# A change to a kernel

A Trainium2 kernel in raw Bass. Each change is traced through the code before it is run; then its result is given, and at the end why.

## The inputs

From the reference program:

~~~python
kernel_name = 'mk_seq_postln_d1_jaxref_r4_d4c86f'
_drawn_inputs = setup_inputs
def setup_inputs(seed: int=0):
    np.random.seed(seed)
    _w = jnp.asarray
    def _L0_attn_setup():
        import jax, jax.numpy as jnp
        import numpy as np
        B, T, D = (2, 512, 1024)
        H = 32
        HKV = 1
        HD = D // H
        key = jax.random.key(seed)
        ks = jax.random.split(key, 9)
        s = lambda fan_in: 1.0 / np.sqrt(fan_in)
        return {'x': jax.random.normal(ks[0], (B, T, D), dtype=jnp.float32), 'wq_w': jax.random.normal(ks[1], (H * HD, D), dtype=jnp.float32) * s(D), 'wq_b': jax.random.normal(ks[2], (H * HD,), dtype=jnp.float32) * 0.02, 'wk_w': jax.random.normal(ks[3], (HKV * HD, D), dtype=jnp.float32) * s(D), 'wk_b': jax.random.normal(ks[4], (HKV * HD,), dtype=jnp.float32) * 0.02, 'wv_w': jax.random.normal(ks[5], (HKV * HD, D), dtype=jnp.float32) * s(D), 'wv_b': jax.random.normal(ks[6], (HKV * HD,), dtype=jnp.float32) * 0.02, 'wo_w': jax.random.normal(ks[7], (D, H * HD), dtype=jnp.float32) * s(H * HD), 'wo_b': jax.random.normal(ks[8], (D,), dtype=jnp.float32) * 0.02}
    _L0_attn_in = _L0_attn_setup()
    def _L0_ffn_setup():
        import jax, jax.numpy as jnp
        import numpy as np
        FP8_MAX = 448.0
        EPS = 1e-12
        key = jax.random.key(seed)
        kx, kw = jax.random.split(key)
        x = jax.random.normal(kx, (8, 512, 1024), dtype=jnp.float32)
        weight = jax.random.normal(kw, (1024, 1024), dtype=jnp.float32) * 0.02
        return {'x': x, 'weight': weight}
    _L0_ffn_in = _L0_ffn_setup()
    _d = {'L0_attn_x': _L0_attn_in['x'], 'L0_attn_wq_w': _L0_attn_in['wq_w'], 'L0_attn_wq_b': _L0_attn_in['wq_b'], 'L0_attn_wk_w': _L0_attn_in['wk_w'], 'L0_attn_wk_b': _L0_attn_in['wk_b'], 'L0_attn_wv_w': _L0_attn_in['wv_w'], 'L0_attn_wv_b': _L0_attn_in['wv_b'], 'L0_attn_wo_w': _L0_attn_in['wo_w'], 'L0_attn_wo_b': _L0_attn_in['wo_b'], 'L0_ffn_weight': _L0_ffn_in['weight']}
    _x0 = _d['L0_attn_x']
    _d['L0_attn_x'] = jax.random.normal(jax.random.fold_in(jax.random.key(seed), 1), (2, 2048, 1024), dtype=_x0.dtype)
    del _x0
    return _d
def setup_inputs(seed=0):
    import zlib
    import numpy as np
    out = dict(_drawn_inputs(seed))
    spreads = {}
    factors = {'L0_attn_wq_b': 31.818, 'L0_attn_wk_b': 64.0, 'L0_attn_wo_b': 3.015}
    for name, (base, spread) in spreads.items():
        noise = np.random.default_rng([zlib.crc32(name.encode()), seed]).standard_normal(out[name].shape)
        drawn = base * np.exp(spread * noise) if base else spread * noise
        out[name] = jnp.asarray(drawn.astype(out[name].dtype))
    for name, factor in factors.items():
        out[name] = (out[name] * factor).astype(out[name].dtype)
    return out
~~~

## The kernel

This version passes the check below. Parts that the changes do not touch are left out, as marked.

~~~python
from contextlib import ExitStack
import concourse.bass as bass
from concourse import mybir
F32 = mybir.dt.float32
F32R = mybir.dt.float32r
BF16 = mybir.dt.bfloat16
I32 = mybir.dt.int32
ALU = mybir.AluOpType
ACT = mybir.ActivationFunctionType
AX = mybir.AxisListType
RMAX = bass.bass_isa.ReduceOp.max
P = 128
FP8_MAX = 448.0
SCALE_EPS = 1e-12
LN_EPS = 1e-5
EXP_SAFE = 60.0
MASKED = -3.0e38
def build(nc, x_t, x, w_qkv, b_qkv, w_o, b_o, w_f, out, B, T, H):
    D = x.shape[1]
    HD = D // H
    KT = D // P
    NB = 512
    TB = B * T // NB
    JB = T // NB
    QT = NB // P
    TT = T // P
    TILES = B * TT
    HG = P // HD
    G = H // HG
    MT = G + 1
    NH = D // 512
    SR = 3 * HD
    SM = SR + 2
    SCALE = float(HD) ** -0.5
    SAFE_NORMS = (EXP_SAFE / SCALE) ** 2
    SLOTS = QT
    TILES_KEPT = 4
    REPS = HD // HG
    FIXED = 4 + HG
    LN = 8
    LN2 = 6
    assert HG == 4 and NH == 2 and TB == KT and G == 2 * QT and JB % 2 == 0 and TT % 2 == 0 and TILES % 4 == 0
    q_hi_d = nc.dram_tensor("q_hi_d", (TB, H * HD, NB), F32).ap()
    q_lo_d = nc.dram_tensor("q_lo_d", (TB, H * HD, NB), F32).ap()
    max_d = nc.dram_tensor("max_d", (2, TB, H, NB), F32).ap()
    wf_sim_d = nc.dram_tensor("wf_sim_d", (P, KT, D), F32).ap()
    x1_d = nc.dram_tensor("x1_d", (TILES, P, D), F32).ap()
    x_tiles = x.rearrange("(n p) d -> n p d", p=P)
    out_tiles = out.rearrange("(n p) d -> n p d", p=P)
    ctx = ExitStack()
    def sem(name):
        return ctx.enter_context(nc.semaphore(name))
    with ctx:
        def sb(name, shape, dt=F32, stack=ctx):
            return stack.enter_context(nc.sbuf_tensor(name, shape, dt))
        ident = sb("ident", [P, P])
        amax_x = sb("amax_x", [P, TILES])
# ... lines 58 to 65 left out
        moments = sb("moments", [P, 2, 4])
# ... lines 67 to 76 left out
            bias = sb("bias", [P, MT], F32, s)
# ... lines 78 to 92 left out
        with ExitStack() as s:
# ... lines 94 to 100 left out
            s.enter_context(nc.sbuf_tensor("wo_stage_rest", [P, 2 * D - 2 * P], F32))
# ... lines 102 to 114 left out
            res = sb("res", [P, 2, D], F32, s)
            q_st = [t[:].rearrange("p h (c n) -> p (h c) n", n=P) for t in (q_st0, q_st1, q_st2)]
        with ExitStack() as s:
            wf_hi = sb("wf_hi", [P, KT, D], F32R, s)
            s.enter_context(nc.sbuf_tensor("bo_place", [P, D], F32))
            wf_lo = sb("wf_lo", [P, KT, D], F32R, s)
            s.enter_context(nc.sbuf_tensor("res_place", [P, D], F32))
# ... lines 122 to 129 left out
        bank = ctx.enter_context(nc.psum_tensor("bank", [P, 8, 512], F32))
        Y_BANK, DEN_BANK, KV_BANK = 7, 6, 6
# ... lines 132 to 179 left out
        pv_done = sem("pv_done")
        acc_done = sem("acc_done")
        den_done = sem("den_done")
        den_read = sem("den_read")
        spread_done = sem("spread_done")
        pv_moved = sem("pv_moved")
        att_ready = sem("att_ready")
        att_hi_cut = sem("att_hi_cut")
        att_cut = sem("att_cut")
        y_done = sem("y_done")
        y_read = sem("y_read")
        res_in = [sem("res_in0"), sem("res_in1")]
        ln1 = sem("ln1")
        x1_sent = [sem("x1_sent0"), sem("x1_sent1")]
        piece_in = sem("piece_in")
        piece_clip = sem("piece_clip")
        piece_sent = sem("piece_sent")
        wf_in = [sem(f"wf_in{k}") for k in range(KT)]
        scale_steps = sem("scale_steps")
        wf_hi_cut, wf_cut = sem("wf_hi_cut"), sem("wf_cut")
        g_all = sem("g_all")
        x1_in = [sem(f"x1_in{i}") for i in range(4)]
        sim_ready = sem("sim_ready")
        t_done = sem("t_done")
        t_hi = sem("t_hi")
        t_lo = sem("t_lo")
# ... lines 206 to 209 left out
        PAIR = 2 * (TT + 1)
        pairs = [(b, k) for b in range(B) for k in range(TT // 2)]
        tiles = [(b, i) for b, k in pairs for i in (TT - 1 - k, k)]
        groups = []
        for p in range(len(pairs)):
            a, c = 2 * p, 2 * p + 1
            if p < len(pairs) - 1:
                groups += [(a, 0), (c, 0), (a, 1), (c, 1)]
            else:
                groups += [(a, 0), (a, 1), (c, 0), (c, 1)]
        lengths = [tiles[q][1] + 1 for q, u in groups]
        begins = [sum(lengths[:n]) for n in range(len(groups))]
        steps = [(n, t) for n in range(len(groups)) for t in range(lengths[n])]
        STEPS = len(steps)
        SLOTS_OVER = 14
        den_at = []
        for n in range(len(groups)):
            at = begins[n] + lengths[n] + 1
            den_at.append(max(at, den_at[-1] + 4) if n else at)
        group_of_den = {at: n for n, at in enumerate(den_at)}
        group_of_end = {begins[n] + lengths[n] - 1: n for n in range(len(groups))}
        last_group = {q: n for n, (q, u) in enumerate(groups)}
        def places(q):
            p, second = divmod(q, 2)
            if p < len(pairs) - 2:
                names = (21, 24, 29, 30, 32, 37, 38, 40, 42) if second else (4, 7, 12, 13, 15, 20, 21, 23, 25)
                base = (p + 1) * PAIR
            elif p == len(pairs) - 2:
                names = (17, 20, 23, 24, 26, 29, 30, 32, 33) if second else (4, 7, 10, 11, 13, 16, 17, 19, 20)
                base = (p + 1) * PAIR
            else:
                names = (39, 40, 40, 41, 40, 40, 41, 42, 43) if second else (30, 33, 34, 35, 36, 37, 38, 39, 40)
                base = p * PAIR
            return [base + at for at in names]
        def at_place(name):
            return {places(q)[name]: q for q in range(TILES)}
        SPLIT, HALF0, HALF0_END, SUM0, HALF1, HALF1_END, SUM1, SCALE_ROW, LARGEST = range(9)
        split_at, sum0_at, sum1_at = at_place(SPLIT), at_place(SUM0), at_place(SUM1)
        scale_at, largest_at = at_place(SCALE_ROW), at_place(LARGEST)
        fillers = {}
        for q in range(TILES):
            at = places(q)
            for half, first, last in ((0, at[HALF0], at[HALF0_END]), (1, at[HALF1], at[HALF1_END])):
                for place in range(first, last + 1):
                    fillers.setdefault(place, []).append((q, half, place - first, last - first + 1))
        PIECE_EVERY, PIECE_CLIP = 6, 4
        def tile_row(q):
            return tiles[q][0] * TT + tiles[q][1]
        def key_tile(s):
            n, t = steps[s]
            b, i = tiles[groups[n][0]]
            return b * TT + (i if t == 0 else t - 1)
        def attended(n):
            q, u = groups[n]
            return flat(att[:, q % TILES_KEPT, u * HG:(u + 1) * HG])
        def y_bank(q, half):
            return DEN_BANK if q == TILES - 1 and half == 1 else Y_BANK
        def wait_apart(eng, semaphore, value):
            eng.wait_ge(semaphore, value)
            eng.sem_inc(passed, 1)
        def one(ap):
            return ap.rearrange("p a n -> p (a n)")
        def flat(ap):
            return ap.rearrange("p k n -> p (k n)")
        block = ctx.enter_context(nc.Block())
        @block.sync
        def _(sp):
            sp.dma_start(bias[:], b_qkv).then_inc(b_in, 16)
            def load_w(m):
                if m >= 2:
                    sp.wait_ge(w_cut, m - 1)
                sp.dma_start(w_stage[:, m % 2], w_qkv[:, m]).then_inc(w_in[m % 2], 16)
# ... lines 282 to 304 left out
            def part_of(n):
                q, u = groups[n]
                b, i = tiles[q]
                return b * JB + i // QT, slice(u * H // 2, (u + 1) * H // 2), slice(i % QT * P, (i % QT + 1) * P)
            def load_queries(n):
                tb, heads, cols = part_of(n)
                for rows, src in ((0, q_hi_h), (HD, q_lo_h), (2 * HD, q_hi_h)):
                    sp.dma_start(q_st[n % 3][rows:rows + HD].bitcast(F32), src[tb, :, heads, cols]).then_inc(q_in[n % 3], 16)
            def load_maxima(n):
                tb, heads, cols = part_of(n)
                sp.dma_start(q_st[n % 3][SR:SM].bitcast(F32), max_d[:, tb, heads, cols]).then_inc(q_in[n % 3], 16)
# ... lines 316 to 356 left out
            for s in range(STEPS + SLOTS_OVER):
# ... lines 358 to 364 left out
                if k < KT:
                    if place == 0:
                        if k >= 1:
                            sp.wait_ge(piece_sent, 16 * k)
                        sp.dma_start(piece[:], w_f[:, k]).then_inc(piece_in, 16)
                    if place == PIECE_CLIP + 1:
                        sp.wait_ge(piece_clip, 2 * k + 2)
                        sp.dma_start(wf_sim_d[:, k], piece[:]).then_inc(piece_sent, 16)
                if s in split_at:
                    q = split_at[s]
                    if q >= 2:
                        sp.wait_ge(x1_sent[q % 2], 16 * (q // 2))
                        sp.wait_ge(ln1, (q - 1) * LN)
                    sp.dma_start(res[:, q % 2], x_tiles[tile_row(q)]).then_inc(res_in[q % 2], 16)
                if s - 1 in scale_at:
                    q = scale_at[s - 1]
                    sp.wait_ge(ln1, q * LN + LN - 1)
                    sp.dma_start(x1_d[tile_row(q)], res[:, q % 2]).then_inc(x1_sent[q % 2], 16)
            sp.wait_ge(spread_done, len(groups))
            sp.wait_ge(piece_sent, 16 * KT)
            for k in range(KT):
                sp.dma_start(wf[:, k], wf_sim_d[:, k]).then_inc(wf_in[k], 16)
            sp.wait_ge(x1_sent[1], 16 * 4)
            for r in range(4):
                sp.dma_start(x1[:, r], x1_d[r]).then_inc(x1_in[r], 16)
            for i in range(2):
                sp.wait_ge(x1_sent[i], 16 * (TILES // 2))
            with sp.Fori(1, TILES // 4) as i:
                for r in range(4):
                    sp.wait_ge(f_read, i * 4 + r + 1)
                    sp.dma_start(x1[:, r], x1_d[bass.ds(i * 4 + r, 1)].rearrange("a p d -> p (a d)")).then_inc(x1_in[r], 16)
            for i in range(2):
                sp.wait_ge(y_sent[i], 16 * (TILES // 2 + 1))
        @block.gpsimd
        def _(pool):
# ... lines 400 to 420 left out
            nc.gpsimd.affine_select(out=spread[:].rearrange("p c (h d) -> p (c h) d", d=HD), in_=spread[:].rearrange("p c (h d) -> p (c h) d", d=HD),
                                    compare_op=ALU.not_equal, fill=1.0, base=0, pattern=[[-REPS, QT * HG], [0, HD]], channel_multiplier=1).then_inc(fixed, 1)
            def inverse_deviation(moments, done, before):
                wait_apart(pool, done, before + (NH + 1))
                nc.gpsimd.tensor_scalar(moments[:, 1:2], moments[:, 1:2], LN_EPS, None, ALU.add).then_inc(done, 1)
                wait_apart(pool, done, before + (NH + 2))
                nc.gpsimd.tensor_tensor(moments[:, 2:3], moments[:, 1:2], exponent[:], ALU.pow).then_inc(done, 1)
            def shift_of(moments, done, before):
                wait_apart(pool, done, before + (NH + 3))
                nc.gpsimd.tensor_scalar(moments[:, 3:4], moments[:, 0:1], moments[:, 2:3], -1.0, ALU.mult, ALU.mult).then_inc(done, 1)
            def cut_x(i, r):
                tb = i * 2 + r
                wait_apart(pool, qkv_done, tb * MT + MT)
                if r == 1:
                    pool.wait_ge(w_cut, MT)
                for half in range(2):
                    k = slice(half * KT // 2, (half + 1) * KT // 2)
                    u = tb * 2 + half
                    wait_apart(pool, xt_in, u * 16 + 16)
                    nc.gpsimd.tensor_copy(xt_hi[:, r, k], xt_raw[:, k]).then_inc(xt_hi_cut, 1)
                    pool.wait_ge(xt_hi_cut, u + 1)
                    nc.gpsimd.tensor_tensor(xt_lo[r][:, k], xt_raw[:, k], xt_hi[:, r, k].bitcast(F32), ALU.subtract).then_inc(xt_cut, 1)
# ... lines 443 to 457 left out
            nc.gpsimd.memset(share[:].bitcast(F32), 2.0 / P).then_inc(fixed, 1)
            for s in range(STEPS + SLOTS_OVER):
                if s < STEPS and steps[s][1] == 0:
                    for p in range(2):
                        pool.wait_ge(p_done, 2 * s + p + 3)
                        tri = prob[:, s % SLOTS, 2 * p:2 * p + 2].rearrange("p g (a n) -> p (g a) n", n=P)
                        nc.gpsimd.affine_select(out=tri, in_=tri, compare_op=ALU.is_ge, fill=0.0, base=0,
                                                pattern=[[0, 2 * HG], [1, P]], channel_multiplier=-1).then_inc(masked, 1)
                if s in split_at:
                    q = split_at[s]
                    pool.wait_ge(att_hi_cut, q + 1)
                    nc.gpsimd.tensor_tensor(att_lo[:], att[:, q % TILES_KEPT], att_hi[:].bitcast(F32), ALU.subtract).then_inc(att_cut, 1)
                if s in sum1_at:
                    q = sum1_at[s]
                    inverse_deviation(moments[:, q % 2], ln1, q * LN)
                    shift_of(moments[:, q % 2], ln1, q * LN)
            pool.wait_ge(scale_steps, 1)
            nc.gpsimd.partition_all_reduce(small[:, 9:10], small[:, 8:9], P, RMAX).then_inc(g_all, 1)
            pool.wait_ge(scale_steps, 4)
            pool.wait_ge(sim_ready, 2)
            def clip(i, r):
                n = i * 4 + r
                pool.wait_ge(x1_in[r % 4], i * 16 + 16 * (r // 4 + 1))
                wait_apart(pool, t_done, n + 1)
                nc.gpsimd.tensor_scalar(x_sim[:, r % 2], x1[:, r % 4], small[:, 14:15], FP8_MAX, ALU.mult, ALU.min).then_inc(sim_ready, 1)
                wait_apart(pool, sim_ready, n * 2 + 1)
                nc.gpsimd.tensor_scalar(x_sim[:, r % 2], x_sim[:, r % 2], -FP8_MAX, None, ALU.max).then_inc(sim_ready, 1)
            clip(0, 1)
            with pool.Fori(0, TILES // 4 - 1) as i:
# ... lines 487 to 495 left out
        def _(act):
# ... lines 497 to 513 left out
            def send(tb, m):
                act.wait_ge(lo_cut, tb * G + (m + 3))
                rows = slice(m * P, (m + 1) * P)
                act.dma_start(q_hi_d[bass.ds(tb, 1), rows].rearrange("a p n -> p (a n)"), part_hi[:, m % 2].bitcast(F32)).then_inc(part_sent[m % 2], 16)
                act.dma_start(q_lo_d[bass.ds(tb, 1), rows].rearrange("a p n -> p (a n)"), part_lo[:, m % 2].bitcast(F32)).then_inc(part_sent[m % 2], 16)
            def add_bias(tb, m, at):
                act.wait_ge(qkv_done, tb * MT + (at + 1 + 2 * MT))
                if m == G:
                    nc.scalar.activation(one(kv[:, bass.ds(tb, 1)]), bank[:, KV_BANK], ACT.Identity, bias=bias[:, m:m + 1]).then_inc(raw_ready, 1)
                else:
                    u = tb * G + m
                    act.wait_ge(lo_cut, u + 1)
                    nc.scalar.activation(raw[:, m % 2], bank[:, m % 2], ACT.Identity, bias=bias[:, m:m + 1]).then_inc(raw_ready, 1)
                    act.wait_ge(norm_done, u + 1)
                    nc.scalar.activation(sq[:, m % 2], bank[:, m % 2], ACT.Square, bias=bias[:, m:m + 1]).then_inc(sq_ready, 1)
            with act.Fori(0, TB - 1) as tb:
                for m in range(MT):
# ... lines 531 to 533 left out
            def square_keys(tb):
                act.wait_ge(centred, tb // JB + 1)
                if tb >= 2:
                    act.wait_ge(k_norm_done, tb - 1)
                nc.scalar.activation(k_square[0:HD, tb % 2], kv[0:HD, tb], ACT.Square).then_inc(k_sq, 1)
            def upper_wo(k):
                act.wait_ge(wo_in[k % 4], 16 * (k // 4 + 1))
                nc.scalar.activation(wo_hi[:, k], wo_stage[:, k % 4], ACT.Copy).then_inc(wo_hi_cut, 1)
# ... lines 542 to 554 left out
            with act.If(needed == 1):
                act.sem_inc(m_sent, 32 * JB)
                with act.Fori(0, B) as b:
                    with act.Fori(0, H) as h:
                        act.wait_ge(m_lo_cut, b * H + h + 2)
                        for c, part in ((0, max_hi), (1, max_lo)):
                            for j in range(JB):
                                act.dma_start(max_d[c].rearrange("t h (q p) -> (t h) q p", p=P)[bass.ds(b * (JB * H) + j * H + h, 1)].rearrange("a q p -> (a q) p"),
                                              part[j * QT:(j + 1) * QT].bitcast(F32)).then_inc(m_sent, 16)
            act.wait_ge(bo_in, 16)
            nc.scalar.activation(bo_parts[:], piece[:], ACT.Copy).then_inc(bo_cut, 1)
            for s in range(STEPS + SLOTS_OVER):
                if s < STEPS:
                    act.wait_ge(pv_done, s + 1)
                    act.wait_ge(acc_done, s + 1)
                    for p in range(2):
                        act.wait_ge(s_done, 2 * s + p + 2)
                        nc.scalar.activation(prob[:, s % SLOTS, 2 * p:2 * p + 2], bank[:, 2 * p:2 * p + 2], ACT.Exp, scale=SCALE).then_inc(p_done, 1)
                if s - 2 in group_of_end:
                    n = group_of_end[s - 2]
                    q = groups[n][0]
                    if n == 0:
                        for sent in part_sent:
                            act.wait_ge(sent, 32 * (TB * G // 2 + 1))
                    act.wait_ge(pv_done, s - 1 + SLOTS)
                    if q >= TILES_KEPT:
                        act.wait_ge(att_cut, q - TILES_KEPT + 1)
                    nc.scalar.activation(attended(n), bank[:, 4 + n % 2], ACT.Copy).then_inc(pv_moved, 1)
                if s in split_at:
                    q = split_at[s]
                    act.wait_ge(att_ready, last_group[q] + 3)
                    act.wait_ge(y_done, 2 * q)
                    nc.scalar.activation(att_hi[:], att[:, q % TILES_KEPT], ACT.Copy).then_inc(att_hi_cut, 1)
                if s in scale_at:
                    q = scale_at[s]
                    act.wait_ge(ln1, q * LN + LN - 2)
                    nc.scalar.activation(res[:, q % 2], res[:, q % 2], ACT.Identity, bias=moments[:, q % 2, 3:4], scale=moments[:, q % 2, 2:3]).then_inc(ln1, 1)
            act.wait_ge(y_done, 2 * TILES)
            for k in range(KT):
                act.wait_ge(wf_in[k], 16)
                nc.scalar.activation(wf_hi[:, k], wf[:, k], ACT.Copy).then_inc(wf_hi_cut, 1)
            def upper(r, n):
                act.wait_ge(t_done, n + 3)
                act.wait_ge(f_done, n + 1)
                nc.scalar.activation(xs_hi[:, r % 2].rearrange("p k n -> p (k n)"),
                                     bank[:, 2 * (r % 2):2 * (r % 2) + 2].rearrange("p k n -> p (k n)"), ACT.Copy).then_inc(t_hi, 1)
            def store(r, n):
                act.wait_ge(ln2, n * LN2 + 6)
                act.dma_start(out_tiles[bass.ds(n, 1)].rearrange("a p d -> p (a d)"), y2[:, r % 2]).then_inc(y_sent[r % 2], 16)
# ... lines 604 to 614 left out
        def _(dve):
            def moments_of(z, stats, moments, done, before):
                for h in range(NH):
                    nc.vector.bn_stats(stats[:, h], z[:, h * 512:(h + 1) * 512]).then_inc(done, 1)
                wait_apart(dve, done, before + NH)
                nc.vector.bn_aggr(moments[:, 0:2], stats[:]).then_inc(done, 1)
            def normalise(z, moments, done, before):
                dve.wait_ge(done, before + (NH + 3))
                nc.vector.tensor_scalar(z, z, moments[:, 0:1], moments[:, 2:3], ALU.subtract, ALU.mult).then_inc(done, 1)
            dve.sem_inc(wf_tile_read, 1)
            dve.sem_inc(norm_read, 2)
# ... lines 626 to 630 left out
            def lower_x(half):
                k = slice(half * KT // 2, (half + 1) * KT // 2)
                dve.wait_ge(xt_hi_cut, half + 1)
                nc.vector.tensor_tensor(xt_lo[0][:, k], xt_raw[:, k], xt_hi[:, 0, k].bitcast(F32), ALU.subtract).then_inc(xt_cut, 1)
# ... lines 635 to 642 left out
            def norm(tb, m):
                dve.wait_ge(norm_done, tb * G + (m + 3))
                nc.vector.reduce_max(norms[:, bass.ds(tb, 1), m:m + 1].rearrange("p a b -> p (a b)"), bank[:, 2 + m % 2], AX.X).then_inc(norm_read, 1)
            def cut_queries(tb, m, at):
                u = tb * G + m
                dve.wait_ge(raw_ready, tb * MT + (at + 3))
                dve.wait_ge(part_sent[m % 2], tb * (16 * G) + 32 * (m // 2 + 1))
                nc.vector.tensor_copy(part_hi[:, m % 2], raw[:, m % 2]).then_inc(hi_cut, 1)
                dve.wait_ge(hi_cut, u + 1)
                nc.vector.tensor_tensor(part_lo[:, m % 2], raw[:, m % 2], part_hi[:, m % 2].bitcast(F32), ALU.subtract).then_inc(lo_cut, 1)
                if m >= 1:
                    norm(tb, m - 1)
                if m == 1:
                    dve.wait_ge(wf_tile_in, tb * 16 + 16)
                    nc.vector.tensor_reduce(amax_w[:, bass.ds(tb, 1)], wf_tile[:], AX.X, ALU.max, apply_absolute_value=True).then_inc(wf_tile_read, 1)
            def sum_keys(tb, at):
                dve.wait_ge(raw_ready, tb * MT + (at + 3))
                nc.vector.reduce_sum(centre_part[0:SR, bass.ds(tb, 1)], one(kv[0:SR, bass.ds(tb, 1)]), AX.X).then_inc(k_summed, 1)
            with dve.Fori(0, TB - 1) as tb:
                for m in range(G):
# ... lines 663 to 665 left out
            def centre_keys(b):
                keys = kv[0:SR, b * JB:(b + 1) * JB]
                dve.wait_ge(k_summed, TB + 2 * b)
                nc.vector.reduce_sum(centre[0:SR, b:b + 1], centre_part[0:SR, b * JB:(b + 1) * JB], AX.X).then_inc(k_summed, 1)
                dve.wait_ge(k_summed, TB + 2 * b + 1)
                nc.vector.tensor_scalar(centre[0:SR, b:b + 1], centre[0:SR, b:b + 1], 1.0 / T, None, ALU.mult).then_inc(k_summed, 1)
                dve.wait_ge(k_summed, TB + 2 * b + 2)
                nc.vector.tensor_scalar(keys, keys, centre[0:SR, b:b + 1], None, ALU.subtract).then_inc(centred, 1)
            def lower_keys(pair):
                blocks = slice(2 * pair, 2 * pair + 2)
                dve.wait_ge(k_hi_cut, pair + 1)
                nc.vector.tensor_tensor(keys[2 * HD:SR, blocks], kv[2 * HD:SR, blocks], keys[2 * HD:SR, blocks].bitcast(F32), ALU.subtract).then_inc(k_lo_cut, 1)
            def key_norm(tb):
                dve.wait_ge(k_norm_done, tb + 1)
                nc.vector.reduce_max(norms[:, tb, G:MT], bank[:, 6 + tb % 2], AX.X).then_inc(k_norm_read, 1)
            def lower_wo(k):
                dve.wait_ge(wo_hi_cut, k + 1)
                nc.vector.tensor_tensor(wo_lo[:, k], wo_stage[:, k % 4], wo_hi[:, k].bitcast(F32), ALU.subtract).then_inc(wo_cut, 1)
# ... lines 684 to 703 left out
            dve.wait_ge(bound_steps, 1)
            nc.vector.tensor_reduce(small[:, 0:1], norms[:, :, 0:G], AX.XY, ALU.max).then_inc(bound_steps, 1)
            nc.vector.tensor_reduce(small[0:HD, 1:2], one(norms[0:HD, :, G:MT]), AX.X, ALU.max).then_inc(bound_steps, 1)
            nc.vector.tensor_reduce(small[:, 2:3], amax_w[:], AX.X, ALU.max).then_inc(bound_steps, 1)
            dve.wait_ge(bound_all, 1)
            nc.vector.tensor_tensor(small[:, 6:7], small[:, 3:4], small[:, 4:5], ALU.mult).then_inc(bound_steps, 1)
            dve.wait_ge(bound_steps, 5)
            nc.vector.tensor_scalar(flag[:], small[:, 6:7], SAFE_NORMS, None, ALU.is_gt).then_inc(flag_ready, 1)
            nc.vector.tensor_scalar(small[:, 13:14], small[:, 5:6], SCALE_EPS, None, ALU.max).then_inc(bound_steps, 1)
            dve.wait_ge(bound_steps, 6)
            nc.vector.reciprocal(small[:, 17:18], small[:, 13:14]).then_inc(bound_steps, 1)
# ... lines 715 to 720 left out
            with dve.If(needed == 1):
# ... lines 722 to 724 left out
                with dve.Fori(0, B) as b:
                    with dve.Fori(0, H) as h:
                        n = b * H + h
                        for q in range(TT):
                            scores = bank[:, 4 * (q % 2):4 * (q % 2) + 4].rearrange("p a n -> p (a n)")[:, 0:(q + 1) * P]
                            dve.wait_ge(m_s_done, n * TT + (q + 1))
                            nc.vector.reduce_max(row_max[:, q:q + 1], scores, AX.X).then_inc(m_s_read, 1)
                        dve.wait_ge(m_turned, n + 3)
                        dve.wait_ge(m_sent, n * (32 * JB) + 32 * JB)
                        nc.vector.tensor_copy(max_hi[:], bank[0:TT, 0, 0:P]).then_inc(m_hi_cut, 1)
                        dve.wait_ge(m_hi_cut, n + 1)
                        nc.vector.tensor_tensor(max_lo[:], bank[0:TT, 0, 0:P], max_hi[:].bitcast(F32), ALU.subtract).then_inc(m_lo_cut, 1)
            def invert(n):
                dve.wait_ge(den_done, n + 3)
                nc.vector.reciprocal(r_den[:], bank[:, DEN_BANK, 0:P]).then_inc(den_read, 1)
            def normalise_group(n):
                dve.wait_ge(spread_done, n + 1)
                dve.wait_ge(pv_moved, n + 3)
                nc.vector.tensor_tensor(attended(n), attended(n), bank[:, DEN_BANK], ALU.mult).then_inc(att_ready, 1)
            def add_residual(q, half):
                cols = slice(half * 512, (half + 1) * 512)
                dve.wait_ge(y_done, 2 * q + half + 1)
                dve.wait_ge(res_in[q % 2], 16 * (q // 2 + 1))
                nc.vector.tensor_tensor(res[:, q % 2, cols], bank[:, y_bank(q, half)], res[:, q % 2, cols], ALU.add).then_inc(y_read, 1)
            dve.wait_ge(bo_cut, 1)
            nc.vector.tensor_tensor(bo_parts[P // 2:P], piece[P // 2:P], bo_parts[P // 2:P].bitcast(F32), ALU.subtract).then_inc(bo_cut, 1)
            for s in range(STEPS + SLOTS_OVER):
                if s < STEPS:
# ... lines 753 to 755 left out
                        dve.wait_ge(den_done, n + 1)
                    if t == 0 and lengths[n] == 1:
                        dve.wait_ge(masked, 2 * n + 2)
                        nc.vector.tensor_copy(acc[:, n % 2], new).then_inc(acc_done, 1)
                    elif t == 1:
                        dve.wait_ge(masked, 2 * n + 2)
                        dve.wait_ge(p_done, 2 * s + 4)
                        nc.vector.tensor_tensor(acc[:, n % 2], prob[:, (s - 1) % SLOTS], new, ALU.add).then_inc(acc_done, 2)
                    elif t > 1:
                        dve.wait_ge(p_done, 2 * s + 4)
                        dve.wait_ge(acc_done, s + SLOTS)
                        nc.vector.tensor_tensor(acc[:, n % 2], acc[:, n % 2], new, ALU.add).then_inc(acc_done, 1)
                if s - 1 in group_of_den:
                    invert(group_of_den[s - 1])
                if s - 3 in group_of_den:
                    normalise_group(group_of_den[s - 3])
                k, place = divmod(s, PIECE_EVERY)
                if k < KT and place == PIECE_CLIP:
                    dve.wait_ge(piece_in, 16 * (k + 1))
                    nc.vector.tensor_scalar(piece[:], piece[:], small[:, 15:16], FP8_MAX, ALU.mult, ALU.min).then_inc(piece_clip, 1)
                    dve.wait_ge(piece_clip, 2 * k + 1)
                    nc.vector.tensor_scalar(piece[:], piece[:], -FP8_MAX, None, ALU.max).then_inc(piece_clip, 1)
                if s in sum0_at:
                    add_residual(sum0_at[s], 0)
                if s in sum1_at:
                    q = sum1_at[s]
                    add_residual(q, 1)
                    dve.wait_ge(y_read, 2 * q + 2)
                    moments_of(res[:, q % 2], stats[:, q % 2], moments[:, q % 2], ln1, q * LN)
                if s in largest_at:
                    q = largest_at[s]
                    dve.wait_ge(ln1, q * LN + LN - 1)
                    nc.vector.tensor_reduce(amax_x[:, q:q + 1], res[:, q % 2], AX.X, ALU.max, apply_absolute_value=True).then_inc(ln1, 1)
            dve.wait_ge(ln1, LN * TILES)
            nc.vector.tensor_reduce(small[:, 8:9], amax_x[:], AX.X, ALU.max).then_inc(scale_steps, 1)
            dve.wait_ge(g_all, 1)
            nc.vector.tensor_scalar(small[:, 12:13], small[:, 9:10], SCALE_EPS, None, ALU.max).then_inc(scale_steps, 1)
            dve.wait_ge(scale_steps, 2)
            nc.vector.reciprocal(small[:, 16:17], small[:, 12:13]).then_inc(scale_steps, 1)
            dve.wait_ge(scale_steps, 3)
            nc.vector.tensor_scalar(small[:, 14:15], small[:, 16:17], FP8_MAX, None, ALU.mult).then_inc(scale_steps, 1)
            dve.wait_ge(scale_steps, 4)
            dve.wait_ge(x1_in[0], 16)
            nc.vector.tensor_scalar(x_sim[:, 0], x1[:, 0], small[:, 14:15], FP8_MAX, ALU.mult, ALU.min).then_inc(sim_ready, 1)
            dve.wait_ge(sim_ready, 1)
            nc.vector.tensor_scalar(x_sim[:, 0], x_sim[:, 0], -FP8_MAX, None, ALU.max).then_inc(sim_ready, 1)
            nc.vector.tensor_tensor(small[:, 18:19], small[:, 14:15], small[:, 15:16], ALU.mult).then_inc(scale_steps, 1)
            dve.wait_ge(scale_steps, 5)
            nc.vector.reciprocal(small[:, 19:20], small[:, 18:19]).then_inc(scale_steps, 1)
            def lower_wf(k):
                dve.wait_ge(wf_hi_cut, k + 1)
                nc.vector.tensor_tensor(wf_lo[:, k], wf[:, k], wf_hi[:, k].bitcast(F32), ALU.subtract).then_inc(wf_cut, 1)
            def lower(r, n):
                dve.wait_ge(t_hi, n + 1)
                dve.wait_ge(f_done, n + 1)
                nc.vector.tensor_tensor(xs_lo[:, r % 2].rearrange("p k n -> p (k n)"),
                                        bank[:, 2 * (r % 2):2 * (r % 2) + 2].rearrange("p k n -> p (k n)"),
                                        xs_hi[:, r % 2].rearrange("p k n -> p (k n)").bitcast(F32), ALU.subtract).then_inc(t_lo, 1)
            def finish(i, r, n):
                s = r % 2
                z = y2[:, s]
                dve.wait_ge(f_done, n + 3)
                dve.wait_ge(y_sent[s], i * 32 + 16 * (r // 2 + 1))
                nc.vector.scalar_tensor_tensor(out=z, in0=bank[:, 4 + 2 * s:4 + 2 * s + NH].rearrange("p a n -> p (a n)"), scalar=small[:, 19:20],
                                               in1=x1[:, r], op0=ALU.mult, op1=ALU.add).then_inc(f_read, 1)
                dve.wait_ge(f_read, n + 5)
                moments_of(z, stats2[:, s], moments2[:, s], ln2, n * LN2)
                normalise(z, moments2[:, s], ln2, n * LN2)
# ... lines 824 to 838 left out
        def _(pe):
            THREE = ((0, 0), (1, 0), (0, 1))
# ... lines 841 to 848 left out
            def norm(tb, m):
                pe.wait_ge(sq_ready, tb * G + (m + 3))
                pe.wait_ge(norm_read, tb * G + (m + 1))
                nc.tensor.matmul(bank[:, 2 + m % 2], head_sum[:], sq[:, m % 2], start=True, stop=True).then_inc(norm_done, 1)
            def project(tb, r, m):
                pe.wait_ge(w_cut, m + 1)
# ... lines 855 to 859 left out
                for k in range(KT):
                    if k % (KT // 2) == 0:
                        pe.wait_ge(xt_cut, tb * 2 + (2 + k // (KT // 2) + 1))
                    for a, c in THREE:
                        last = nc.tensor.matmul(dst, (w_hi, w_lo)[a][:, m, k], (xt_hi[:, r], xt_lo[r])[c][:, k],
                                                start=(k == 0 and a == c == 0), stop=(k == KT - 1 and c == 1))
                last.then_inc(qkv_done, 1)
            def project_block(tb, r):
                for m in range(MT):
                    project(tb, r, m)
                    if m >= 1:
                        norm(tb, m - 1)
# ... lines 872 to 875 left out
            def turn_values():
                pe.wait_ge(raw_ready, (TB - 1) * MT + 3)
                for tt in range(TILES):
                    tb, q = tt // QT, tt % QT
                    last = nc.tensor.transpose(bank[:, 4 + tt // (TILES // 2), tt % (TILES // 2) * HD:(tt % (TILES // 2) + 1) * HD],
                                               kv[SR:P, tb, q * P:(q + 1) * P], ident[SR:P, SR:P])
                last.then_inc(v_turned, 1)
            def key_norm(tb):
                pe.wait_ge(k_sq, tb + 1)
                if tb >= 2:
                    pe.wait_ge(k_norm_read, tb - 1)
                nc.tensor.matmul(bank[:, 6 + tb % 2], head_sum[0:HD, :], k_square[0:HD, tb % 2], start=True, stop=True).then_inc(k_norm_done, 1)
# ... lines 888 to 900 left out
            with pe.If(needed == 1):
                pe.sem_inc(m_turned, 2)
                with pe.Fori(0, B) as b:
                    with pe.Fori(0, H // 2) as hp:
                        for r in range(2):
                            n = b * H + r + hp * 2
                            pe.wait_ge(m_q_in[r], b * (48 * H // 2) + hp * 48 + 48)
                            for q in range(TT):
# ... lines 909 to 912 left out
                                for c in range(q // 4 + 1):
# ... lines 914 to 917 left out
                                    if own:
                                        last = nc.tensor.matmul(dst[:, width - P:width], ident_bf[:], mask_bf[:], start=False, stop=True)
                                last.then_inc(m_s_done, 1)
                            pe.wait_ge(m_s_read, n * TT + (TT + 2))
                            nc.tensor.transpose(bank[0:TT, 0, 0:P], row_max[:], ident[:]).then_inc(m_turned, 1)
            pe.wait_ge(fixed, FIXED + 1)
            pe.wait_ge(k_lo_cut, TB // 2)
            pe.wait_ge(v_copied, 1)
            def half_projection(q, half, part, parts):
                todo = [(k, a, c) for k in range(KT) for a, c in THREE]
                cols = slice(half * 512, (half + 1) * 512)
                dst = bank[:, y_bank(q, half)]
                if part == 0:
                    pe.wait_ge(wo_cut, KT)
                    pe.wait_ge(bo_cut, 2)
                    pe.wait_ge(att_cut, q + 1)
                    if y_bank(q, half) == Y_BANK:
                        pe.wait_ge(y_read, 2 * q + half)
                    else:
                        pe.wait_ge(att_ready, len(groups) + 2)
                    nc.tensor.matmul(dst, share[:], bo_parts[:, cols], start=True, stop=False, skip_group_check=True)
                for at in range(len(todo) * part // parts, len(todo) * (part + 1) // parts):
                    k, a, c = todo[at]
                    last = nc.tensor.matmul(dst, (att_hi, att_lo)[a][:, k], (wo_hi, wo_lo)[c][:, k, cols],
                                            start=False, stop=(at == len(todo) - 1), skip_group_check=True)
                if part == parts - 1:
                    last.then_inc(y_done, 1)
            def scores(s):
                n, t = steps[s]
                if t == 0:
                    pe.wait_ge(q_in[n % 3], 64 * (n // 3 + 1))
                queries = q_st[n % 3].rearrange("p (a g) n -> p a g n", g=HG)
                k = key_tile(s)
                for p in range(2):
                    pe.wait_ge(p_done, 2 * s + p + 1)
                    for g in (2 * p, 2 * p + 1):
                        last = nc.tensor.matmul(bank[:, g].rearrange("p (a n) -> p a n", n=P), keys[:, k // QT, k % QT * P:(k % QT + 1) * P], queries[:, :, g], start=True, stop=True)
                    last.then_inc(s_done, 1)
            def weigh_values(s):
                n, t = steps[s]
                if t == 0:
                    pe.wait_ge(pv_moved, n + 1)
                    pe.wait_ge(masked, 2 * n + 2)
                pe.wait_ge(p_done, 2 * s + 4)
                k = key_tile(s)
                for g in range(HG):
                    last = nc.tensor.matmul(bank[g * HD:(g + 1) * HD, 4 + n % 2], v_t[:, k // QT, k % QT], prob[:, s % SLOTS, g],
                                            start=(t == 0), stop=(t == lengths[n] - 1), skip_group_check=True)
                last.then_inc(pv_done, 1)
            def denominators(n):
                pe.wait_ge(att_ready, n + 2)
                pe.wait_ge(acc_done, begins[n] + lengths[n] + SLOTS)
                for g in range(HG):
                    for c in range(QT):
                        last = nc.tensor.matmul(bank[c * HD:(c + 1) * HD, DEN_BANK, 0:P], head_col[:, g], acc[:, n % 2, g, c * P:(c + 1) * P],
                                                start=(g == 0), stop=(g == HG - 1), skip_group_check=True)
                last.then_inc(den_done, 1)
            def spread_out(n):
                pe.wait_ge(den_read, n + 1)
                for c in range(QT):
                    last = nc.tensor.matmul(bank[:, DEN_BANK, c * P:(c + 1) * P], spread[:, c], r_den[:], start=True, stop=True)
                last.then_inc(spread_done, 1)
            for s in range(-1, STEPS + SLOTS_OVER):
                if s + 1 < STEPS:
                    scores(s + 1)
                if 1 <= s <= STEPS:
                    weigh_values(s - 1)
                if s in group_of_den:
                    denominators(group_of_den[s])
                if s - 3 in group_of_den:
                    spread_out(group_of_den[s - 3])
                for q, half, part, parts in fillers.get(s, []):
                    half_projection(q, half, part, parts)
            def turn(r, n):
                pe.wait_ge(sim_ready, n * 2 + 2)
                pe.wait_ge(t_lo, n + 1)
                for k in range(KT):
                    last = nc.tensor.transpose(bank[:, 2 * (r % 2) + k // 4, (k % 4) * P:(k % 4 + 1) * P], x_sim[:, r % 2, k * P:(k + 1) * P], ident[:])
                last.then_inc(t_done, 1)
            def product(r, n):
                pe.wait_ge(t_lo, n + 3)
                pe.wait_ge(f_read, n + 3)
                for h in range(NH):
                    cols = slice(h * 512, (h + 1) * 512)
                    for k in range(KT):
                        pe.wait_ge(wf_cut, k + 1)
                        for a, c in THREE:
                            last = nc.tensor.matmul(bank[:, 4 + 2 * (r % 2) + h], (xs_hi, xs_lo)[a][:, r % 2, k], (wf_hi, wf_lo)[c][:, k, cols],
                                                    start=(k == 0 and a == c == 0), stop=(k == KT - 1 and c == 1))
                last.then_inc(f_done, 1)
            pe.wait_ge(y_read, 2 * TILES)
            turn(0, 0)
            with pe.Fori(0, TILES // 4 - 1) as i:
# ... lines 1011 to 1019 left out
HEADS = 32
def kernel(L0_attn_x, L0_attn_wq_w, L0_attn_wq_b, L0_attn_wk_w, L0_attn_wk_b, L0_attn_wv_w, L0_attn_wv_b,
# ... lines 1022 to 1026 left out
    B, T, D = x.shape
    kt = D // P
    def by_partition(w):
        return np.ascontiguousarray(w.reshape(kt, P, -1).transpose(1, 0, 2))
# ... lines 1031 to 1044 left out
    aps = {n: nc.dram_tensor(n, a.shape, mybir.dt.from_np(a.dtype), kind="ExternalInput").ap() for n, a in arrays.items()}
    out = nc.dram_tensor("out", (B * T, D), F32, kind="ExternalOutput").ap()
# ... lines 1047 to 1050 left out
~~~

## The check

Each version is built for the chip and then run in the instruction-level simulator with its race detector on. The run must end, and the outputs must be finite and agree with the reference within bounds. A version can fail by a data race, a semaphore race, a deadlock, NaN or inf, wrong values, a read of memory that it has not written, or a refusal by the build. The simulator fills memory that was never written with NaN and refuses most reads of bytes that still belong to an earlier tile. The race detector takes semaphore waits and drains, with what follows from them, as order. Queue order serves between TensorE's matmuls and transposes, except in the row-tile case below; on another engine it does not order a compute instruction's write after an earlier compute instruction's read, whatever the distance. It also counts as data races, when nothing orders them, two engines on one PSUM bank and 32-partition quadrant, reads included; two matmuls from different row tiles of one tiling mode into one bank and quadrant; and two Pool instructions in which different Q7 cores both read or both write the same 16 partitions, the cores being counted from each operand's start partition. A wait on an engine's compute instruction covers its earlier compute instructions. Most reads of SBUF or PSUM bytes last written under another tensor's name are refused, padding included.

## Change 1, to the kernel above

~~~diff
--- before.py
+++ after.py
@@ -37,7 +37,7 @@
     TILES_KEPT = 4
     REPS = HD // HG
     FIXED = 4 + HG
-    LN = 8
+    LN = 6
     LN2 = 6
     assert HG == 4 and NH == 2 and TB == KT and G == 2 * QT and JB % 2 == 0 and TT % 2 == 0 and TILES % 4 == 0
     q_hi_d = nc.dram_tensor("q_hi_d", (TB, H * HD, NB), F32).ap()
@@ -190,6 +190,8 @@
         y_read = sem("y_read")
         res_in = [sem("res_in0"), sem("res_in1")]
         ln1 = sem("ln1")
+        scaled = sem("scaled")
+        measured = sem("measured")
         x1_sent = [sem("x1_sent0"), sem("x1_sent1")]
         piece_in = sem("piece_in")
         piece_clip = sem("piece_clip")
@@ -221,37 +223,41 @@
         begins = [sum(lengths[:n]) for n in range(len(groups))]
         steps = [(n, t) for n in range(len(groups)) for t in range(lengths[n])]
         STEPS = len(steps)
-        SLOTS_OVER = 14
+        BATCHES = STEPS // 2
+        BATCHES_OVER = 5
+        SLOTS_OVER = 2 * BATCHES_OVER
         den_at = []
         for n in range(len(groups)):
-            at = begins[n] + lengths[n] + 1
-            den_at.append(max(at, den_at[-1] + 4) if n else at)
+            at = (begins[n] + lengths[n] + 2) // 2
+            den_at.append(max(at, den_at[-1] + 2) if n else at)
         group_of_den = {at: n for n, at in enumerate(den_at)}
-        group_of_end = {begins[n] + lengths[n] - 1: n for n in range(len(groups))}
+        moved_at = {}
+        for n in range(len(groups)):
+            moved_at.setdefault((begins[n] + lengths[n] - 1) // 2 * 2 + 3, []).append(n)
         last_group = {q: n for n, (q, u) in enumerate(groups)}
         def places(q):
             p, second = divmod(q, 2)
             if p < len(pairs) - 2:
-                names = (21, 24, 29, 30, 32, 37, 38, 40, 42) if second else (4, 7, 12, 13, 15, 20, 21, 23, 25)
+                names = (21, 24, 30, 30, 32, 38, 38, 39, 44, 45) if second else (4, 6, 12, 12, 14, 20, 20, 22, 27, 28)
                 base = (p + 1) * PAIR
             elif p == len(pairs) - 2:
-                names = (17, 20, 23, 24, 26, 29, 30, 32, 33) if second else (4, 7, 10, 11, 13, 16, 17, 19, 20)
+                names = (17, 20, 24, 24, 26, 30, 30, 31, 34, 35) if second else (4, 6, 10, 10, 12, 16, 16, 18, 22, 23)
                 base = (p + 1) * PAIR
             else:
-                names = (39, 40, 40, 41, 40, 40, 41, 42, 43) if second else (30, 33, 34, 35, 36, 37, 38, 39, 40)
+                names = (39, 40, 40, 40, 40, 40, 40, 40, 41, 42) if second else (31, 34, 34, 34, 36, 36, 36, 37, 40, 41)
                 base = p * PAIR
             return [base + at for at in names]
         def at_place(name):
             return {places(q)[name]: q for q in range(TILES)}
-        SPLIT, HALF0, HALF0_END, SUM0, HALF1, HALF1_END, SUM1, SCALE_ROW, LARGEST = range(9)
-        split_at, sum0_at, sum1_at = at_place(SPLIT), at_place(SUM0), at_place(SUM1)
+        SPLIT, HALF0, HALF0_END, SUM0, HALF1, HALF1_END, SUM1, DEVIATION, SCALE_ROW, LARGEST = range(10)
+        split_at, sum0_at, sum1_at, deviation_at = at_place(SPLIT), at_place(SUM0), at_place(SUM1), at_place(DEVIATION)
         scale_at, largest_at = at_place(SCALE_ROW), at_place(LARGEST)
         fillers = {}
         for q in range(TILES):
             at = places(q)
             for half, first, last in ((0, at[HALF0], at[HALF0_END]), (1, at[HALF1], at[HALF1_END])):
-                for place in range(first, last + 1):
-                    fillers.setdefault(place, []).append((q, half, place - first, last - first + 1))
+                for place in range(first // 2, last // 2 + 1):
+                    fillers.setdefault(place, []).append((q, half, place - first // 2, (last - first) // 2 + 1))
         PIECE_EVERY, PIECE_CLIP = 6, 4
         def tile_row(q):
             return tiles[q][0] * TT + tiles[q][1]
@@ -374,11 +380,11 @@
                     q = split_at[s]
                     if q >= 2:
                         sp.wait_ge(x1_sent[q % 2], 16 * (q // 2))
-                        sp.wait_ge(ln1, (q - 1) * LN)
+                        sp.wait_ge(measured, q - 1)
                     sp.dma_start(res[:, q % 2], x_tiles[tile_row(q)]).then_inc(res_in[q % 2], 16)
                 if s - 1 in scale_at:
                     q = scale_at[s - 1]
-                    sp.wait_ge(ln1, q * LN + LN - 1)
+                    sp.wait_ge(scaled, q + 1)
                     sp.dma_start(x1_d[tile_row(q)], res[:, q % 2]).then_inc(x1_sent[q % 2], 16)
             sp.wait_ge(spread_done, len(groups))
             sp.wait_ge(piece_sent, 16 * KT)
@@ -467,8 +473,8 @@
                     q = split_at[s]
                     pool.wait_ge(att_hi_cut, q + 1)
                     nc.gpsimd.tensor_tensor(att_lo[:], att[:, q % TILES_KEPT], att_hi[:].bitcast(F32), ALU.subtract).then_inc(att_cut, 1)
-                if s in sum1_at:
-                    q = sum1_at[s]
+                if s in deviation_at:
+                    q = deviation_at[s]
                     inverse_deviation(moments[:, q % 2], ln1, q * LN)
                     shift_of(moments[:, q % 2], ln1, q * LN)
             pool.wait_ge(scale_steps, 1)
@@ -570,13 +576,12 @@
                     for p in range(2):
                         act.wait_ge(s_done, 2 * s + p + 2)
                         nc.scalar.activation(prob[:, s % SLOTS, 2 * p:2 * p + 2], bank[:, 2 * p:2 * p + 2], ACT.Exp, scale=SCALE).then_inc(p_done, 1)
-                if s - 2 in group_of_end:
-                    n = group_of_end[s - 2]
+                for n in moved_at.get(s, []):
                     q = groups[n][0]
                     if n == 0:
                         for sent in part_sent:
                             act.wait_ge(sent, 32 * (TB * G // 2 + 1))
-                    act.wait_ge(pv_done, s - 1 + SLOTS)
+                    act.wait_ge(pv_done, begins[n] + lengths[n] + SLOTS)
                     if q >= TILES_KEPT:
                         act.wait_ge(att_cut, q - TILES_KEPT + 1)
                     nc.scalar.activation(attended(n), bank[:, 4 + n % 2], ACT.Copy).then_inc(pv_moved, 1)
@@ -587,8 +592,8 @@
                     nc.scalar.activation(att_hi[:], att[:, q % TILES_KEPT], ACT.Copy).then_inc(att_hi_cut, 1)
                 if s in scale_at:
                     q = scale_at[s]
-                    act.wait_ge(ln1, q * LN + LN - 2)
-                    nc.scalar.activation(res[:, q % 2], res[:, q % 2], ACT.Identity, bias=moments[:, q % 2, 3:4], scale=moments[:, q % 2, 2:3]).then_inc(ln1, 1)
+                    act.wait_ge(ln1, q * LN + LN)
+                    nc.scalar.activation(res[:, q % 2], res[:, q % 2], ACT.Identity, bias=moments[:, q % 2, 3:4], scale=moments[:, q % 2, 2:3]).then_inc(scaled, 1)
             act.wait_ge(y_done, 2 * TILES)
             for k in range(KT):
                 act.wait_ge(wf_in[k], 16)
@@ -765,10 +770,10 @@
                         dve.wait_ge(p_done, 2 * s + 4)
                         dve.wait_ge(acc_done, s + SLOTS)
                         nc.vector.tensor_tensor(acc[:, n % 2], acc[:, n % 2], new, ALU.add).then_inc(acc_done, 1)
-                if s - 1 in group_of_den:
-                    invert(group_of_den[s - 1])
-                if s - 3 in group_of_den:
-                    normalise_group(group_of_den[s - 3])
+                if s % 2 == 0 and s // 2 in group_of_den:
+                    invert(group_of_den[s // 2])
+                if s % 2 == 0 and s // 2 - 1 in group_of_den:
+                    normalise_group(group_of_den[s // 2 - 1])
                 k, place = divmod(s, PIECE_EVERY)
                 if k < KT and place == PIECE_CLIP:
                     dve.wait_ge(piece_in, 16 * (k + 1))
@@ -784,9 +789,9 @@
                     moments_of(res[:, q % 2], stats[:, q % 2], moments[:, q % 2], ln1, q * LN)
                 if s in largest_at:
                     q = largest_at[s]
-                    dve.wait_ge(ln1, q * LN + LN - 1)
-                    nc.vector.tensor_reduce(amax_x[:, q:q + 1], res[:, q % 2], AX.X, ALU.max, apply_absolute_value=True).then_inc(ln1, 1)
-            dve.wait_ge(ln1, LN * TILES)
+                    dve.wait_ge(scaled, q + 1)
+                    nc.vector.tensor_reduce(amax_x[:, q:q + 1], res[:, q % 2], AX.X, ALU.max, apply_absolute_value=True).then_inc(measured, 1)
+            dve.wait_ge(measured, TILES)
             nc.vector.tensor_reduce(small[:, 8:9], amax_x[:], AX.X, ALU.max).then_inc(scale_steps, 1)
             dve.wait_ge(g_all, 1)
             nc.vector.tensor_scalar(small[:, 12:13], small[:, 9:10], SCALE_EPS, None, ALU.max).then_inc(scale_steps, 1)
@@ -977,17 +982,24 @@
                 for c in range(QT):
                     last = nc.tensor.matmul(bank[:, DEN_BANK, c * P:(c + 1) * P], spread[:, c], r_den[:], start=True, stop=True)
                 last.then_inc(spread_done, 1)
-            for s in range(-1, STEPS + SLOTS_OVER):
-                if s + 1 < STEPS:
-                    scores(s + 1)
-                if 1 <= s <= STEPS:
-                    weigh_values(s - 1)
-                if s in group_of_den:
-                    denominators(group_of_den[s])
-                if s - 3 in group_of_den:
-                    spread_out(group_of_den[s - 3])
-                for q, half, part, parts in fillers.get(s, []):
+            def between(u):
+                if u in group_of_den:
+                    denominators(group_of_den[u])
+                if u - 1 in group_of_den:
+                    spread_out(group_of_den[u - 1])
+                for q, half, part, parts in fillers.get(u, []):
                     half_projection(q, half, part, parts)
+            for u in range(BATCHES):
+                scores(2 * u)
+                between(u)
+                scores(2 * u + 1)
+                if u >= 1:
+                    weigh_values(2 * u - 2)
+                    weigh_values(2 * u - 1)
+            weigh_values(STEPS - 2)
+            weigh_values(STEPS - 1)
+            for u in range(BATCHES, BATCHES + BATCHES_OVER):
+                between(u)
             def turn(r, n):
                 pe.wait_ge(sim_ready, n * 2 + 2)
                 pe.wait_ge(t_lo, n + 1)
~~~

### Trace

1. Hunks in order.
   - `LN` goes 8 to 6; `scaled` and `measured` are new semaphores.
   - `den_at` now counts batches of two steps; `moved_at` replaces `group_of_end`; `SLOTS_OVER` becomes 10; `places` gains `DEVIATION`; fillers are keyed by batch.
   - SP waits on `measured` and `scaled` instead of `ln1`.
   - Pool's deviation work moves from `sum1_at` to `deviation_at`.
   - ACT moves bank `4 + n % 2` from `moved_at` and increments `scaled`.
   - DVE inverts and normalises at even `s`, and increments `measured`.
   - PE runs two scores, then two weighings, per batch, with `between(u)` in the middle.

2. Constants. TT=16, TILES=32, 64 groups, PAIR=34, STEPS=544, BATCHES=272. Pair k has lengths 16-k, k+1, 16-k, k+1; the last pair has 9, 9, 8, 8. All bases are even, so filler batches line up. The DVE, ACT, Pool and SP loops run to s=553; `between` runs to u=276.

3. `ln1` arithmetic. `moments_of` adds 3 (two `bn_stats`, one `bn_aggr`), `inverse_deviation` waits for 3 and 4 and adds 2, and `shift_of` waits for 5 and adds 1. That is 6 = LN. ACT waits `q * LN + LN`, the shift itself. `scaled` is raised only by ACT and `measured` only by DVE, so q+1, q-1 and TILES count correctly.

4. Can DVE's `ln1` increments for tile q+1 mix with Pool's for q? Normally `largest_at` of q, which waits `scaled` q+1, precedes `sum1_at` of q+1: relative slots 28 before 38, 45 (11 of the next pair) before 20, and 35 before 36. The last pair differs: q=30 has LARGEST at 41, and q=31 has SUM1 at 40, so DVE issues `bn_stats` for 31 earlier than that wait. The first `add_residual(31, 0)` waits `y_done` 63; PE's half waits `att_cut` 32; Pool raises that at SPLIT 39, after its deviation work for 30 at 37. The check lets a wait on an engine's compute instruction cover its earlier compute instructions, so `shift_of` for 30 is ordered before `bn_stats` for 31. The line `pe.wait_ge(att_cut, q + 1)` closes the suspicion.

5. Buffers `res`, `moments` and `stats`, by parity. SP reloads `res[q % 2]` after `x1_sent` and `measured` q-1, which covers tile q-2. `largest_at` for 29 is at 35, before SUM1 of 31. ACT's in-place scaling follows the Pool chain, which follows `bn_aggr` and thus the `bn_stats` reads; DVE's maximum and SP's store both wait `scaled`. No unordered reuse appears. SP's last store is at relative 42, inside the limit 43.

6. PE against ACT. Batch u issues scores 2u, between, scores 2u+1, weighings 2u-2 and 2u-1. Exp s needs `pv_done` s+1; the counters start at 4, as the other waits imply, so weighing s-4 is needed. Exp 2u+1 needs weighing 2u-3, in batch u-1; exp 2u needs 2u-4, also there. Weighing 2u-1 needs exp 2u-1, and scores 2u had already waited for it. At the start nothing is weighed in batch 0. At the end 542 and 543 are weighed after the loop; exp 543 needs 539, in batch 270. There is no cycle in this part.

7. Moves. With x=end-1 and v=x//2, the move sits at s=2v+3, after exp 2v+3. Weighing x belongs to batch v+1, after scores 2v+3, and exp 2v+3 needs only weighing 2v-1. The tightest reuse is k=0: group 0 ends at 16, group 2 begins at 17. Weighing 15 is in batch 8, the move at s=17, and weighing 17 in batch 9 waits `pv_moved` 3. Scores 17 are issued in batch 8, so ACT can arrive. Groups 2 and 3 share s=35; the list holds both, in order. The new wait `begins[n] + lengths[n] + SLOTS` names exactly the last weighing of the group. The last move is at 545, before normalising at 548.

8. Denominators. For k=0 the batches are 9, 11, 17, 19; for k=1 they are 25, 27, 34, 36; the last pair has relative 5, 10, 14, 18. `denominators` needs the accumulator of step end-1, which is at most 2u-2, whose scores precede batch u. `invert` at s=2u follows acc 2u, whose scores precede `between(u)`. `spread_out` in batch u+1 waits that inversion, and `normalise_group` at 2u+2 follows. The gap of two batches lets the next `att_ready` be met.

9. Could DVE stop on the partly printed `den_done` wait before a normalisation that PE needs? Group n begins at least at end[n-2]+1, and 2u for the denominators of n-2 is at most end+2, so the block is at 2u-1 or later; the preceding normalisation is at 2u-2 or earlier. The delayed short groups, such as batch 11, are reused much later (step 33). No cycle. `DEN_BANK` sharing stays guarded by `den_read` and `att_ready`, and `r_den` by `den_done`, which follows the earlier spread on PE.

10. Fillers. An ordinary first tile has halves in batches 3–6 and 7–10, with sums at 12 and 20, after acc of the same even step; PE has already issued scores 12 and 20. Half 1 waits `y_read`, met by the sum at 12. The second tile's split at 21 needs the first tile's half 1 from batch 10, before scores 21. Its own half 1 ends in next-pair batch 2, matching the next split at 4. Pair 14 repeats this at 16/17 and 30/31.

11. The tail. Tile 30 has one part each in relative batches 17 and 18. Tile 31 has both in batch 20, half 0 on `Y_BANK` and half 1 on `DEN_BANK`, the latter after `att_ready` 66 from normalisation at 38. The split at 39 precedes batch 20 and waits `y_done` 62, from batch 18. The deviation at 40, scaling at 41 and maximum at 42 all advance. Pool's `masked` work is finished by then.

12. PSUM pairs. Banks 0–3 are still handed over by `p_done`, 4 and 5 by `pv_moved`, 7 by `y_read`. The PSUM page says two engines on one bank and quadrant collide even at different addresses; each handover here covers the whole bank.

13. Unseen lines. SP's query loads (358–364) and the head of DVE's accumulation are left out; whether they name `group_of_end` or depend on the old order is not shown. The printed lines show no conflict, and PE's scores wait on `q_in` for the loads of `q_st`.

14. Weighing. Slots, counts and buffers all close. The riskiest place is tile 31's `bn_stats` on `ln1` before the maximum of tile 30, closed by `pe.wait_ge(att_cut, q + 1)`. The forecast is a pass, with residual risk in the omitted loader.

Verdict before the run: it passes the check (chance of passing: 85 in 100).

### Result

The version passed the check. It also gave the right result on a Trainium2 chip.

## Why change 1 passed

A near version failed with a semaphore race:

~~~text
SemaphoreRace: DVE (I-8616) increments semaphore 173:ln1 from 247 to 248 and is not ordered after SP (I-717)'s wait for it >= 247, which can be met by Activation (I-5670) (incremented it to 247) and also by this update: on hardware the wait may pass after either.
~~~

From that version to this one:

~~~diff
--- before.py
+++ after.py
@@ -38,5 +38,5 @@
     REPS = HD // HG
     FIXED = 4 + HG
-    LN = 8
+    LN = 6
     LN2 = 6
     assert HG == 4 and NH == 2 and TB == KT and G == 2 * QT and JB % 2 == 0 and TT % 2 == 0 and TILES % 4 == 0
@@ -191,4 +191,6 @@
         res_in = [sem("res_in0"), sem("res_in1")]
         ln1 = sem("ln1")
+        scaled = sem("scaled")
+        measured = sem("measured")
         x1_sent = [sem("x1_sent0"), sem("x1_sent1")]
         piece_in = sem("piece_in")
@@ -379,9 +381,9 @@
                     if q >= 2:
                         sp.wait_ge(x1_sent[q % 2], 16 * (q // 2))
-                        sp.wait_ge(ln1, (q - 1) * LN)
+                        sp.wait_ge(measured, q - 1)
                     sp.dma_start(res[:, q % 2], x_tiles[tile_row(q)]).then_inc(res_in[q % 2], 16)
                 if s - 1 in scale_at:
                     q = scale_at[s - 1]
-                    sp.wait_ge(ln1, q * LN + LN - 1)
+                    sp.wait_ge(scaled, q + 1)
                     sp.dma_start(x1_d[tile_row(q)], res[:, q % 2]).then_inc(x1_sent[q % 2], 16)
             sp.wait_ge(spread_done, len(groups))
@@ -591,6 +593,6 @@
                 if s in scale_at:
                     q = scale_at[s]
-                    act.wait_ge(ln1, q * LN + LN - 2)
-                    nc.scalar.activation(res[:, q % 2], res[:, q % 2], ACT.Identity, bias=moments[:, q % 2, 3:4], scale=moments[:, q % 2, 2:3]).then_inc(ln1, 1)
+                    act.wait_ge(ln1, q * LN + LN)
+                    nc.scalar.activation(res[:, q % 2], res[:, q % 2], ACT.Identity, bias=moments[:, q % 2, 3:4], scale=moments[:, q % 2, 2:3]).then_inc(scaled, 1)
             act.wait_ge(y_done, 2 * TILES)
             for k in range(KT):
@@ -788,7 +790,7 @@
                 if s in largest_at:
                     q = largest_at[s]
-                    dve.wait_ge(ln1, q * LN + LN - 1)
-                    nc.vector.tensor_reduce(amax_x[:, q:q + 1], res[:, q % 2], AX.X, ALU.max, apply_absolute_value=True).then_inc(ln1, 1)
-            dve.wait_ge(ln1, LN * TILES)
+                    dve.wait_ge(scaled, q + 1)
+                    nc.vector.tensor_reduce(amax_x[:, q:q + 1], res[:, q % 2], AX.X, ALU.max, apply_absolute_value=True).then_inc(measured, 1)
+            dve.wait_ge(measured, TILES)
             nc.vector.tensor_reduce(small[:, 8:9], amax_x[:], AX.X, ALU.max).then_inc(scale_steps, 1)
             dve.wait_ge(g_all, 1)
~~~

The weak place is the last pair. Tile 30 has `SCALE_ROW` at 40 and `LARGEST` at 41, while tile 31 has `SUM1` at 40, so DVE issues `bn_stats` for 31 before its own wait on tile 30's scaling.

The near version kept `LN = 8`, and ACT's scaling also raised `ln1`. There 247 = 30 * 8 + 7 is SP's wait `q * LN + LN - 1` for tile 30's store. ACT should supply it, but DVE's update, likely the first `bn_stats` of 31, has no order after ACT's increment. Counted first, it could release SP before `res` was scaled. The rule behind the message: an increment that a wait does not count, but that could meet it in place of one that it counts, must be ordered after that wait or after the increments that it counts.

Here ACT raises only `scaled`, and SP waits `sp.wait_ge(scaled, q + 1)`, which no other engine can meet. `measured` likewise belongs to DVE alone. `ln1` keeps three DVE and three Pool increments a tile, hence `LN = 6`. Its own boundary, 186 for tile 30, holds because PE's `pe.wait_ge(att_cut, q + 1)` for 31 covers Pool's earlier `shift_of`, and DVE's sums follow `y_done`.

The kernel before the change shared `ln1` safely: tile 30's `LARGEST` at 40, waiting for the scaling, preceded tile 31's `SUM1` at 41.

The trace in hindsight. The forecast was right. Steps 3 and 4 decided it: step 3 gives `scaled` to ACT alone and `measured` to DVE alone, and step 4 finds 41 after 40 in the last pair and orders Pool's increments before DVE's through `att_cut`. It weighed Pool against DVE; the near run shows ACT against DVE was the pair that broke, and step 3's sole-owner count closes that.



Step 13 named the unseen query loader as a doubt; steps 6 and 9 rest partly on unseen lines, the counters' starting values and the head of DVE's accumulation. The simulator's pass settles these for the simulator, and the separate chip run gave the right result.

To carry over. When places are rescheduled so that one tile's statistics can be issued before the previous tile's scaling is awaited, check for each wait on a shared counter that every increment it does not count is ordered after it or after the increments it counts, at the last pair as well; a semaphore raised only by one engine's compute instructions closes the doubt.
